# A change to a kernel

A Trainium2 kernel in raw Bass. Each change is traced through the code before it is run; then its result is given, and at the end why.

## The inputs

From the reference program:

~~~python
kernel_name = 'mk_xattn_ffn_d1_seqx_r4_41db5a'
~~~

The reference program's inputs, by name, type and shape:

~~~text
x: float32 [8, 256, 256]
ctx_1024: float32 [8, 120, 256]
mask_SxS2_bk1: bool [256, 120]
mask_BxS2_bf0: bool [8, 120]
L0_xattn_Wq: float32 [256, 256]
L0_xattn_bq: float32 [256]
L0_xattn_Wk: float32 [256, 256]
L0_xattn_bk: float32 [256]
L0_xattn_Wv: float32 [256, 256]
L0_xattn_bv: float32 [256]
L0_xattn_Wo: float32 [256, 256]
L0_xattn_bo: float32 [256]
L0_ffn_router_w: float32 [256, 8]
L0_ffn_router_b: float32 [8]
L0_ffn_expert_w: float32 [8, 256, 256]
L0_ffn_expert_b: float32 [8, 256]
~~~

## The kernel

This version passes the check below. Parts that the changes do not touch are left out, as marked.

~~~python
from contextlib import ExitStack
import concourse.bass as bass
from concourse import mybir
F32 = mybir.dt.float32
F32R = mybir.dt.float32r
BF16 = mybir.dt.bfloat16
U8 = mybir.dt.uint8
U32 = mybir.dt.uint32
I32 = mybir.dt.int32
ALU = mybir.AluOpType
ACT = mybir.ActivationFunctionType
AX_X = mybir.AxisListType.X
P = 128
BIG = float(2 ** 100)
EPS = 1e-5
def xattn_moe_kernel(nc, x, ctx_in, attn_mask, key_mask, Wq, Wk, Wv, Wo, bq_bk, bv, bo,
                     router_w, router_b, expert_w, expert_b, out):
    B, T, D = x.shape
    S = key_mask.shape[0] - 8
    E = router_w.shape[1]
    H = 16
    DK = D // H
    SCALE = 1.0 / float(DK) ** 0.5
    KC = D // P
    TH = T // P
    G = 4
    NQ = H // G
    NP = TH * 2
    NF = 8
    NT = B * TH
    M0 = 8
    SB = B - 2
    NS = SB * TH
    NB = NS + E - 1
    EP = E // 2
    NU = TH * EP
    HR = 8
    CW = D + 4
# ... lines 39 to 45 stand in the diff
    with es:
        def sb(name, shape, dt=F32):
            return es.enter_context(nc.sbuf_tensor(name, shape, dt))
# ... lines 49 to 52 left out
        idm = sb("idm", [P, S], BF16)
        sel = sb("sel", [P, M0, S], BF16)
        ind8 = sb("ind8", [P, 8])
        ind = sb("ind", [P, 2])
        iota8 = sb("iota8", [P, E])
        mhalf = sb("mhalf", [P, TH])
        w_nat = sb("w_nat", [P, 4, KC, D])
# ... lines 60 to 72 left out
        am8 = sb("am8", [P, T], U8)
        kp8 = sb("kp8", [P, B], U8)
        amf = sb("amf", [P, T], BF16)
        kpf = sb("kpf", [P, B])
# ... lines 77 to 89 left out
        kH = sb("kH", [P, KC, S], F32R)
        kL = sb("kL", [P, 2, KC, S])
        kbH = sb("kbH", [P, 3, KC, 2, S], F32R)
        kbL = sb("kbL", [P, 3, KC, 2, S], F32R)
        va = sb("va", [S, 3, H, 2, DK])
        nm = sb("nm", [P, 2, TH, KC, M0], BF16)
        tT = sb("tT", [P, B, KC, T], BF16)
# ... lines 97 to 143 left out
        ebn = sb("ebn", [33, E, D])
        ebp = sb("ebp", [33, E, D], F32R)
# ... lines 146 to 171 left out
        NLATE = 13
        S_ = {}
        def s(name):
            if name not in S_:
# ... lines 176 to 186 stand in the diff
        ITER = range(-1, B + 2)
        def hidden_buf(b):
            return (xH, xL) if b == B - 1 else (hH, hL)
        UB = [(OV, PJ)[n % 2] for n in range(NU)] + [(OV, PJ, TR)[n % 3] for n in range(NU)]
        def unit(u):
            b, n = SB + u // NU, u % NU
# ... lines 193 to 198 left out
        def _(sp):
# ... lines 200 to 204 left out
            sp.dma_start(am8[:, :], attn_mask).then_inc(s("d_mk"), 16)
            sp.dma_start(kp8[:, :], key_mask).then_inc(s("d_mk"), 16)
# ... lines 207 to 215 left out
            sp.dma_start(ebn[0:1, :, :], expert_b.rearrange("(o e) d -> o e d", o=1)).then_inc(s("d_eb"), 16)
            sp.dma_start(ebn[32:33, :, :], expert_b.rearrange("(o e) d -> o e d", o=1)).then_inc(s("d_eb"), 16)
            sp.wait_ge(s("c_dve"), 2)
            sp.dma_start(rows_d.rearrange("(e r) d -> r e d", e=E)[0:P],
                         zer[:, :].unsqueeze(1).to_broadcast([P, E, CW])).then_inc(s("d_z"), 16)
            sp.wait_ge(s("g_e"), EP)
# ... lines 222 to 227 left out
            sp.wait_ge(s("g_e"), KC * EP)
            sp.wait_ge(s("v_be"), 2)
# ... lines 230 to 233 left out
            for t in range(NS, NT):
                sp.wait_ge(s("v_dn"), (t // TH - SB) * NU + (EP - 1) * TH + t % TH + 1)
# ... lines 236 to 240 left out
        def _(pool):
# ... lines 242 to 251 left out
            pool.affine_select(out=idm[:, :], in_=idm[:, :], compare_op=ALU.not_equal, fill=1.0,
                               base=-M0, pattern=[[-1, S]], channel_multiplier=1).then_inc(c, 1)
# ... lines 254 to 256 left out
            pool.tensor_copy(sel[:, :, :], idm[:, :].unsqueeze(1).to_broadcast([P, M0, S])).then_inc(c, 1)
# ... lines 258 to 260 left out
            pool.affine_select(out=sel[:, :, :], in_=sel[:, :, :], compare_op=ALU.not_equal, fill=1.0,
                               base=0, pattern=[[-1, M0], [0, S]], channel_multiplier=1).then_inc(c, 1)
            def late_constants():
# ... lines 264 to 279 left out
                pool.memset(ebp[:, :, :].bitcast(F32), 0.0).then_inc(n, 1)
                pool.wait_ge(n, NLATE - 2)
# ... lines 282 to 290 left out
            def add_bo(b):
# ... lines 292 to 294 left out
                pool.tensor_tensor(xr[:, tiles(b), 0:D], xr[:, tiles(b), 0:D], bo_b[:, :].unsqueeze(1).to_broadcast([P, TH, D]),
                                   ALU.add).then_inc(s("g_xbo"), 1)
            def rsqrt2(b):
                pool.wait_ge(s("v_ve2"), b + 1)
                pool.tensor_tensor(xr[:, tiles(b), C_RS], ve2[:, :], mhalf[:, :], ALU.pow).then_inc(s("g_r2"), 1)
# ... lines 300 to 305 stand in the diff
                                            xr[:, t, :], None).then_inc(s("d_sc"), 16)
            def store_block(j):
                pool.wait_ge(s("v_by"), j + 1)
# ... lines 309 to 324 stand in the diff
                pool.tensor_copy(eH[:, k, e0:e0 + 2, :], e_nat[:, e0:e0 + 2, :]).then_inc(s("g_eH"), 1)
                pool.wait_ge(s("g_eH"), n + 1)
                pool.tensor_tensor(eL[:, k, e0:e0 + 2, :], e_nat[:, e0:e0 + 2, :],
                                   eH[:, k, e0:e0 + 2, :].bitcast(F32), ALU.subtract).then_inc(s("g_e"), 1)
            def ctx_split(b):
                if b >= 3:
                    pool.wait_ge(s("p_v"), b - 2)
                pool.tensor_copy(cH[:, b % 3, :, :], ctxs[:, b, :, :]).then_inc(s("g_cH"), 1)
# ... lines 333 to 394 stand in the diff
            return range(max(sum(table[B + 1], [])) + 1, n)
        RT_LG = RT[:, 256:256 + TH * E].rearrange("p (h e) -> p h e", h=TH)
        RT_RK = RT[:, 272:272 + TH * E].rearrange("p (h e) -> p h e", h=TH)
        RT_TOT = RT[:, 288:288 + E]
        RTb = RT[:, 0:KC * T // 2].bitcast(BF16).rearrange("p (c t) -> p c t", c=KC)
        @block.tensor
        def _(pe):
# ... lines 402 to 413 left out
            def a_keys(b):
                pe.wait_ge(s("v_cL") if b == 0 else s("g_cL"), max(b, 1))
                for m in range(KC):
                    t = three(PJ[:, m * S:(m + 1) * S],
                              (lambda k: wH[:, 1, k, m * P:(m + 1) * P], lambda k: wL[:, 1, k, m * P:(m + 1) * P]),
                              (lambda k: cH[:, b % 3, k, :], lambda k: cL[:, b % 3, k, :]))
                t.then_inc(s("p_k"), 1)
            def a_values(b):
                if b == 0:
                    pe.wait_ge(s("v_w"), 3)
# ... lines 424 to 429 left out
            def a_queries(b):
                pe.wait_ge(s("v_xL"), b + 1)
                if b == 0:
                    pe.wait_ge(s("v_w"), 2)
                for m in range(KC):
                    t = three(PJk[:, m, :],
                              (lambda k: wH[:, 0, k, m * P:(m + 1) * P], lambda k: wL[:, 0, k, m * P:(m + 1) * P]),
                              (lambda k: xH[:, k, :], lambda k: xL[:, k, :]))
                t.then_inc(s("p_q"), 1)
# ... lines 439 to 446 stand in the diff
                    if n >= 1:
                        pe.wait_ge(s("v_mx"), 2 * n - 1 + rr)
                    pe.matmul(MX[rr][:, 0:G * S], tT[:, b, 0, h * P:(h + 1) * P],
                              idm[:, :].unsqueeze(1).to_broadcast([P, G, S]), start=True, stop=False)
                for c in range(KC):
                    for rr in range(2):
                        rows = tile_row(2 * rp + rr)
                        t = pe.matmul(MX[rr][:, c * 2 * S:(c + 1) * 2 * S], qH[rows, b % 3, c, h * P:(h + 1) * P],
                                      kbH[rows, b % 3, c, :, :], start=False, stop=(c == KC - 1))
                        if c == KC - 1:
                            t.then_inc(s("p_mx"), 1)
            def turn_max(b):
                pe.wait_ge(s("v_mx"), 2 * NP * (b + 1))
                for c in range(KC):
                    for h in range(TH):
                        t = pe.transpose(RTb[0:M0, c, h * P:(h + 1) * P], nm[:, b % 2, h, c, :], identb[:, :])
                t.then_inc(s("p_T"), 1)
            def st(b, g):
                n = NQ * b + g
# ... lines 466 to 472 stand in the diff
                        pe.wait_ge(s("a_exp"), 2 * n - 1 + rr)
                    pe.matmul(ST[rr][0:S, :], sel[:, 2 * (2 * rp + rr) + e, :], tT[:, b, :, :], start=True, stop=False)
                for c in range(KC):
                    for n3, (kb, q) in enumerate(((kbH, qH), (kbL, qH), (kbH, qL))):
                        for rr in range(2):
                            rows = tile_row(2 * rp + rr)
                            t = pe.matmul(ST[rr][0:S, c * T:(c + 1) * T], kb[rows, b % 3, c, e, :], q[rows, b % 3, c, :],
                                          start=False, stop=(c == KC - 1 and n3 == 2))
                            if c == KC - 1 and n3 == 2:
                                t.then_inc(s("p_st"), 1)
            def pv(b, g):
# ... lines 484 to 486 left out
                if g % 2 == 0 and n:
                    pe.wait_ge(s("a_ov"), 2 * b + g // 2)
# ... lines 489 to 492 left out
            def c_out_turn(b):
                pe.wait_ge(s("a_ov"), 2 * b + 2)
# ... lines 495 to 516 left out
            def c_logits(b):
# ... lines 518 to 520 left out
                if b > SB:
                    pe.wait_ge(s("v_acc"), b - SB)
# ... lines 523 to 527 left out
            def r_ranks(b):
                pe.wait_ge(s("v_oh"), b + 1)
                if b >= 1:
                    pe.wait_ge(s("v_slot"), b)
                for h in range(TH):
                    t = TH * b + h
                    pe.matmul(RT_RK[:, h, :], utri[:, :], oh[:, t, :], start=True, stop=False)
                    m = pe.matmul(RT_RK[:, h, :], onesb[:, :], cum[:, t, :], start=False, stop=True)
                if b == SB - 1:
                    m = pe.matmul(RT_TOT, onesb[:, :], cum[:, NS, :], start=True, stop=True)
                m.then_inc(s("p_rk"), 1)
            def r_gates_turn(b):
                pe.wait_ge(s("v_dsp"), b - SB + 1)
                if b > SB:
                    pe.wait_ge(s("v_acc"), b - SB)
                for h in range(TH):
                    t = pe.transpose(RT[0:E, h * P:(h + 1) * P], dsp[:, b % 2, h, :], identf[:, :])
                t.then_inc(s("p_dT"), 1)
            def r_bias(b):
                pe.wait_ge(s("a_dT"), b - SB + 1)
                for h in range(TH):
                    t = pe.matmul(RTk[:, h, :], dT[:, h * P:(h + 1) * P], eb[:, :], start=True, stop=True)
                t.then_inc(s("p_bs"), 1)
            experts = {}
            def load_experts(js):
                for j in js:
                    if j == 0:
                        pe.wait_ge(s("v_be"), 1)
                    if j < NB:
                        experts[j] = pe.value_load(be[0:1, j:j + 1], min_val=0, max_val=E - 1)
            def block_step(j):
                if j < NB:
                    pe.wait_ge(s("a_hb"), j + 1)
                    if j == 0:
                        pe.wait_ge(s("v_mx"), 2 * NP * B)
                    if j >= 2:
                        pe.wait_ge(s("v_bL"), j - 1)
                    for k in range(KC):
                        t = pe.transpose(TURN[j % 2][:, k * P:(k + 1) * P], hnb[:, j % 2, k * P:(k + 1) * P], identf[:, :])
                    t.then_inc(s("p_bT"), 1)
                if j >= 2:
                    m = j - 2
                    e = experts.pop(m)
# ... lines 571 to 577 stand in the diff
                    prod = PROD[m % 2].rearrange("p (o d) -> p o d", o=1)
                    pe.matmul(prod, oner[:, :], ebp[:, bass.ds(e, 1), :], start=True, stop=False)
                    for k in range(KC):
# ... lines 581 to 583 left out
                    t.then_inc(s("p_by"), 1)
            def dense_unit(u):
                b, p, h, bank = unit(u)
                if u == 0:
                    pe.wait_ge(s("g_e"), KC * EP)
                if u % NU == 0:
                    pe.wait_ge(s("v_hL"), b + 1)
                if u == 0:
                    pe.wait_ge(s("a_ov"), 2 * B)
                if bank is PJ:
                    pe.wait_ge(s("v_x1"), B)
                if bank is TR:
                    pe.wait_ge(s("v_hL"), B)
                before = [w for w in range(u) if UB[w] is bank]
                if before:
                    pe.wait_ge(s("v_dn"), before[-1] + 1)
                hi, lo = hidden_buf(b)
                three(bank[:, :].rearrange("p (e d) -> p e d", e=2),
                      (lambda k: hi[:, k, h * P:(h + 1) * P], lambda k: lo[:, k, h * P:(h + 1) * P]),
                      (lambda k: eH[:, k, 2 * p:2 * p + 2, :], lambda k: eL[:, k, 2 * p:2 * p + 2, :])).then_inc(s("p_dn"), 1)
            def read(name, b, per=1):
                if 0 <= b < B:
                    pe.wait_ge(s(name), per * (b + 1))
            def keep_warm(n):
                for _ in range(n):
                    pe.matmul(ST[0][:, :], warm[:, 0:P], warm[:, :], start=True, stop=True)
            pe.wait_ge(s("c_warm"), 1)
            keep_warm(18)
            pe.wait_ge(s("v_w"), 1)
            a_keys(0)
            pe.wait_ge(s("c_pool"), NCONST)
            a_x_turn(0)
            keep_warm(6)
# ... lines 617 to 622 stand in the diff
                for f in range(NF):
# ... lines 624 to 633 stand in the diff
                        if isS:
                            st(i, 0)
                    if f == 1:
                        if isM:
                            mx(M, 0)
                        if isA:
                            read("v_hL", R)
# ... lines 641 to 660 stand in the diff
                            read("v_va", A)
                            if isC:
# ... lines 663 to 670 stand in the diff
                        if isC:
                            read("v_xL", A)
                            c_norm_turn(C)
# ... lines 674 to 679 stand in the diff
                        if isS:
                            pv(i, 1)
                        if isC:
# ... lines 683 to 708 stand in the diff
                    for j in at(STEPS, i, f):
                        block_step(j)
            for j in left(STEPS, NB + 2):
                block_step(j)
            for u in left(DENSE, 2 * NU):
                dense_unit(u)
        @block.scalar
        def _(act):
            def block_part(j):
                if j < NB:
                    act.wait_ge(s(f"d_hb{j % HR}"), 16 * (j // HR + 1))
                    if j >= 2:
                        act.wait_ge(s("p_bT"), j - 1)
                    act.activation(hnb[:, j % 2, :], hb[:, j % HR, 0:D], ACT.Identity, scale=hb[:, j % HR, C_RS:C_RS + 1],
                                   bias=hb[:, j % HR, C_NB:C_NB + 1]).then_inc(s("a_hb"), 1)
                if 1 <= j <= NB:
                    m = j - 1
                    act.wait_ge(s("p_bT"), m + 1)
                    if m >= 3:
                        act.wait_ge(s("p_by"), m - 2)
# ... lines 729 to 734 stand in the diff
                        act.wait_ge(s("p_pv"), n - 1)
                    act.activation(pr[:, (2 * g + rr) % PR, :, :], ST[rr][0:S, :], ACT.Exp, scale=SCALE).then_inc(s("a_exp"), 1)
            def out_copy(b, half):
                act.wait_ge(s("p_pv"), 4 * b + 2 * half + 2)
                if b >= 1:
                    act.wait_ge(s("p_ot"), TH * b)
                act.activation(ou[:, 2 * half:2 * half + 2, :], OVg, ACT.Copy).then_inc(s("a_ov"), 1)
            def keys_high(b):
# ... lines 743 to 749 stand in the diff
            def x_high(b):
                act.wait_ge(s("p_xT"), b + 1)
                if b >= 1:
                    act.wait_ge(s("p_q"), b)
                act.activation(xH[:, :, :], TR[:, :], ACT.Copy).then_inc(s("a_xH"), 1)
            def queries_high(b):
                act.wait_ge(s("p_q"), b + 1)
                for m in range(KC):
                    act.activation(qH[:, b % 3, m, :], PJk[:, m, :], ACT.Identity,
                                   bias=bqk[:, 0, m:m + 1]).then_inc(s("a_qH"), 1)
            def gate_exp(b):
                act.wait_ge(s("v_lc"), b + 1)
                act.activation(le[:, :, :], lc[:, :, :], ACT.Exp).then_inc(s("a_le"), 1)
            def norm_high(b):
# ... lines 764 to 766 left out
                act.activation(oH[:, :, :], TR[:, :], ACT.Copy).then_inc(s("a_onH"), 1)
            def hidden_high(b):
# ... lines 769 to 771 left out
                act.activation(hidden_buf(b)[0][:, :, :], TR[:, :], ACT.Copy).then_inc(s("a_hH"), 1)
            def max_copy(b):
                act.wait_ge(s("p_T"), b + 1)
                act.activation(tT[0:M0, b, :, :], RTb[0:M0], ACT.Copy).then_inc(s("a_T"), 1)
            def hidden(b):
# ... lines 777 to 779 left out
                for h in range(TH):
                    t = TH * b + h
                    a = act.activation(hn[:, h, :], xr[:, t, 0:D], ACT.Identity, scale=xr[:, t, C_RS:C_RS + 1],
                                       bias=xr[:, t, C_NB:C_NB + 1])
                a.then_inc(s("a_hn"), 1)
            def gates_copy(b):
                act.wait_ge(s("p_dT"), b - SB + 1)
# ... lines 787 to 797 stand in the diff
                act.activation(wH[:, i, :, :], w_nat[:, i, :, :], ACT.Copy).then_inc(s("a_w"), 1)
            act.dma_start(w_nat[:, 1, :, :], Wk).then_inc(s("d_w1"), 16)
            act.dma_start(w_nat[:, 0, :, :], Wq).then_inc(s("d_w0"), 16)
            act.dma_start(w_nat[:, 2, :, :], Wv).then_inc(s("d_w2"), 16)
            act.dma_start(ctxs[:, 1:B, :, :], ctx_in[:, 1:B, :, :]).then_inc(s("d_c1"), 16)
# ... lines 803 to 805 left out
            act.activation(cH[:, 0, :, :], ctxs[:, 0, :, :], ACT.Copy).then_inc(s("a_cH"), 1)
            weight_high(1)
            weight_high(2)
            act.wait_ge(s("d_bqk"), 16)
# ... lines 810 to 816 stand in the diff
                isA, isM, isS, isC, isR = (0 <= n < B for n in (A, M, i, C, R))
                for f in range(NF):
                    if f == 0:
                        if isC:
                            out_copy(C, 1)
                        if isA:
                            keys_high(A)
                        if isR:
# ... lines 825 to 856 stand in the diff
                    act.activation(rH[:, :, :], r_nat[:, :, :], ACT.Copy).then_inc(s("a_r"), 1)
            for j in left(STEPS, NB + 3):
                block_part(j)
        @block.vector
        def _(v):
# ... lines 862 to 866 left out
            v.memset(warm[:, :], 1.0).then_inc(s("c_warm"), 1)
            v.memset(zer[:, 0:C_ID], 0.0)
            v.memset(zer[:, C_ID:CW].bitcast(U32), 2 * B * T).then_inc(s("c_dve"), 1)
            v.memset(va[:, :, :, 1, :], 1.0).then_inc(s("c_dve"), 1)
            v.memset(done[:, :, 0:1], 1.0).then_inc(s("c_dve"), 1)
            def ln_stats(src, stt, mvt, vet, name):
# ... lines 873 to 878 left out
                v.tensor_scalar(vet[:, :], mvt[:, :, 1], EPS, None, ALU.add).then_inc(s(name), 1)
# ... lines 880 to 884 left out
            def ln1_apply(b):
# ... lines 886 to 888 left out
                for h in range(TH):
                    i = v.tensor_scalar(xn[:, h, :], xr[:, TH * b + h, 0:D], mv1[:, h, 0:1], rs1[:, h:h + 1],
                                        ALU.subtract, ALU.mult)
                i.then_inc(s("v_xn"), 1)
# ... lines 893 to 899 stand in the diff
                                               op0=ALU.add, op1=ALU.subtract)
                i.then_inc(s("v_kL"), 1)
            def values(bn):
                v.wait_ge(s("p_v"), bn + 1)
                if bn >= 3:
                    v.wait_ge(s("p_pv"), NQ * (bn - 2))
                v.tensor_tensor(va[:, bn % 3, :, 0, :], TR[0:S, 0:D].rearrange("p (h d) -> p h d", h=H),
                                bv_b[0:S, :].rearrange("p (h d) -> p h d", h=H), ALU.add).then_inc(s("v_va"), 1)
            def empty_rows(b):
                v.wait_ge(s("v_mx"), 2 * NP * (b + 1))
                link(v.tensor_scalar(mg[:, :], nm[:, b % 2, :, 0, 0], BIG / 2, None, ALU.is_lt))
                link(v.reciprocal(mr[:, :], mg[:, :]))
                link(v.tensor_tensor(nanf[:, b % 2, :], mg[:, :], mr[:, :], ALU.mult))
            def x_low(bn):
                v.wait_ge(s("a_xH"), bn + 1)
                v.tensor_tensor(xL[:, :, :], TRk, xH[:, :, :].bitcast(F32), ALU.subtract).then_inc(s("v_xL"), 1)
            def queries_low(bn):
                pn = bn % 3
                v.wait_ge(s("a_qH"), KC * (bn + 1))
                if bn >= 3:
                    v.wait_ge(s("p_st"), 2 * NQ * (bn - 2))
                for m in range(KC):
                    i = v.scalar_tensor_tensor(out=qL[:, pn, m, :], in0=PJk[:, m, :], scalar=bqk[:, 0, m:m + 1],
                                               in1=qH[:, pn, m, :].bitcast(F32), op0=ALU.add, op1=ALU.subtract)
                i.then_inc(s("v_qL"), 1)
            def route_logits(b):
                v.wait_ge(s("p_lg"), b + 1)
                link(v.tensor_tensor(lg[:, :, :], RT_LG,
                                     rb_b[:, :].unsqueeze(1).to_broadcast([P, TH, E]), ALU.add))
                for h in range(TH):
                    i = v.max(mx8[:, h, :], lg[:, h, :])
                link(i)
                v.tensor_tensor(lc[:, :, :], lg[:, :, :], mx8[:, :, 0:1].to_broadcast([P, TH, E]),
                                ALU.subtract).then_inc(s("v_lc"), 1)
                for h in range(TH):
                    i = v.max_index(ix8[:, h, :], mx8[:, h, :], lg[:, h, :])
                link(i)
                link(v.tensor_scalar(ixf[:, :], ix8[:, :, 0], float(E - 1), None, ALU.min))
# ... lines 938 to 957 left out
            def slots(b):
                v.wait_ge(s("p_rk"), b + 1)
                link(v.tensor_tensor(rk[:, :, :], RT_RK, oh[:, tiles(b), :], ALU.mult))
                v.tensor_reduce(slot[:, tiles(b)], rk[:, :, :], AX_X, ALU.max).then_inc(s("v_slot"), 1)
# ... lines 962 to 964 left out
            def blocks():
                link(v.tensor_copy(tot[:, :], RT_TOT))
                link(v.tensor_tensor(cmpn[:, :, :], tot[:, :].unsqueeze(2).to_broadcast([P, E, NS]), j128[:, :, :], ALU.is_gt))
                link(v.tensor_reduce(nblk[:, :], cmpn[:, :, :], AX_X, ALU.add))
                link(v.tensor_tensor(trin[:, :, :], tri8[:, :, :], nblk[:, :].unsqueeze(1).to_broadcast([P, E, E]), ALU.mult))
                link(v.tensor_reduce(sbk[:, :], trin[:, :, :], AX_X, ALU.add))
                link(v.tensor_tensor(endb[:, :], sbk[:, :], nblk[:, :], ALU.add))
                v.scalar_tensor_tensor(out=first[:, :], in0=endb[:, :], scalar=-float(P), in1=tot[:, :],
                                       op0=ALU.mult, op1=ALU.add)
                link(v.tensor_tensor(done[:, :, 1:E + 1], endb[:, :].unsqueeze(1).to_broadcast([P, NB, E]),
                                     jblk[:, :].unsqueeze(2).to_broadcast([P, NB, E]), ALU.is_le))
                v.tensor_tensor(mine[:, :, :], done[:, :, 0:E], done[:, :, 1:E + 1], ALU.subtract)
                link(v.tensor_tensor(place[:, :, :], first[:, :].unsqueeze(1).to_broadcast([P, NB, E]),
                                     jrow[:, :].unsqueeze(2).to_broadcast([P, NB, E]), ALU.add))
                link(v.tensor_tensor(place[:, :, :], place[:, :, :], mine[:, :, :], ALU.mult))
                v.tensor_reduce(ra[:, :], place[:, :, :], AX_X, ALU.max).then_inc(s("v_be"), 1)
                link(v.tensor_reduce(bef[:, :], done[:, :, 1:E + 1], AX_X, ALU.add))
                v.tensor_scalar(be[:, :], bef[:, :], float(E - 1), None, ALU.min).then_inc(s("v_be"), 1)
            def maxima(b, i):
                h, rp = i // 2, i % 2
                if i == 0 and b >= 2:
                    v.wait_ge(s("p_T"), b - 1)
                for rr in range(2):
                    r = 2 * rp + rr
                    v.wait_ge(s("p_mx"), 2 * (NP * b + i) + rr + 1)
                    v.tensor_reduce(nm[:, b % 2, h, :, 2 * r:2 * r + 2],
                                    MX[rr][:, 0:G * S].rearrange("p (c e s) -> p c e s", c=KC, e=2),
                                    AX_X, ALU.max, negate=True).then_inc(s("v_mx"), 1)
# ... lines 993 to 1007 left out
            def norm_low(b):
                v.wait_ge(s("a_onH"), b + 1)
                v.tensor_tensor(oL[:, :, :], TRk, oH[:, :, :].bitcast(F32), ALU.subtract).then_inc(s("v_onL"), 1)
# ... lines 1011 to 1013 left out
                v.tensor_tensor(xr[:, tiles(b), 0:D], xr[:, tiles(b), 0:D], PJk, ALU.add).then_inc(s("v_x1"), 1)
# ... lines 1015 to 1026 left out
            def block_part(j):
                if 1 <= j <= NB:
# ... lines 1029 to 1032 left out
                    v.tensor_tensor(bL[:, m % 3, :, :], TURN[m % 2].rearrange("p (k t) -> p k t", k=KC),
                                    bH[:, m % 3, :, :].bitcast(F32), ALU.subtract).then_inc(s("v_bL"), 1)
                if j >= 3:
                    m = j - 3
                    v.wait_ge(s("p_by"), m + 1)
                    if m >= HR:
                        v.wait_ge(s(f"d_o{m % HR}"), 16 * (m // HR))
                    v.scalar_tensor_tensor(out=ob[:, m % HR, :], in0=PROD[m % 2], scalar=hb[:, m % HR, C_GATE:C_GATE + 1],
                                           in1=hb[:, m % HR, 0:D], op0=ALU.mult, op1=ALU.add).then_inc(s("v_by"), 1)
            def dense_part(u):
                b, p, h, bank = unit(u)
                v.wait_ge(s("v_dsp"), b - SB + 1)
                v.wait_ge(s("p_dn"), u + 1)
# ... lines 1046 to 1051 left out
                i.then_inc(s("v_dn"), 1)
                v.wait_ge(s("v_dn"), u + 1)
            def weight_low(n):
                i = ORDER[n]
                v.wait_ge(s("a_w"), n + 1)
                v.tensor_tensor(wL[:, i, :, :], w_nat[:, i, :, :], wH[:, i, :, :].bitcast(F32), ALU.subtract).then_inc(s("v_w"), 1)
# ... lines 1058 to 1060 left out
            v.tensor_tensor(cL[:, 0, :, :], ctxs[:, 0, :, :], cH[:, 0, :, :].bitcast(F32), ALU.subtract).then_inc(s("v_cL"), 1)
            v.wait_ge(s("c_pool"), NCONST)
            v.tensor_reduce(ind[:, :], ind8[:, :].rearrange("p (r e) -> p e r", e=2), AX_X, ALU.add).then_inc(s("c_dve"), 1)
# ... lines 1064 to 1072 left out
            for i in ITER:
                A, M, C, R = i + 2, i + 1, i - 1, i - 2
                isA, isM, isS, isC, isR = (0 <= n < B for n in (A, M, i, C, R))
                for f in range(NF):
                    if f == 0:
                        if isA:
                            ln1_stats(A)
                        if isA:
                            keys_low(A)
                        if isR:
                            hidden_low(R)
                    if f == 1:
                        if isM:
                            maxima(M, 0)
# ... lines 1087 to 1136 stand in the diff
                        block_part(j)
                if i == -1:
                    v.wait_ge(s("a_r"), 1)
                    v.tensor_tensor(rL[:, :, :], r_nat[:, :, :], rH[:, :, :].bitcast(F32), ALU.subtract).then_inc(s("v_r"), 1)
            for j in left(STEPS, NB + 3):
                block_part(j)
            for u in left(SUMS, 2 * NU):
# ... lines 1144 to 1147 left out
def _layouts(np, inputs):
    i = {n.replace("L0_xattn_", "").replace("L0_ffn_", ""): np.asarray(a) for n, a in inputs.items()}
    D, H = i["Wq"].shape[0], 16
# ... lines 1151 to 1154 left out
    B, S = ctx.shape[1:]
# ... lines 1156 to 1182 left out
~~~

## The check

Each version is built for the chip and then run in the instruction-level simulator with its race detector on. The run must end, and the outputs must be finite and agree with the reference within bounds. A version can fail by a data race, a semaphore race, a deadlock, NaN or inf, wrong values, a read of memory that it has not written, or a refusal by the build. The simulator fills memory that was never written with NaN and refuses most reads of bytes that still belong to an earlier tile.

## Change 1, to the kernel above

~~~diff
--- before.py
+++ after.py
@@ -39,7 +39,7 @@
     C_RS, C_NB, C_GATE, C_ID = D, D + 1, D + 2, D + 3
     CAPR = P + NS * P
     U0 = CAPR // P
-    EARLY = 5
+    EARLY = 6
     es = ExitStack()
     rows_d = nc.dram_tensor("rows_by_expert", [E * CAPR, CW], F32).ap()
     out_rows = out.rearrange("b t d -> (b t) d")
@@ -176,11 +176,11 @@
                 S_[name] = sem(name)
             return S_[name]
         for n in ("d_w0 d_w1 d_w2 d_w3 d_e d_bqk d_mk d_bias d_z d_c0 d_c1 d_out d_sc "
-                  "c_pool c_late c_warm c_dve p_dn v_dn a_T a_dT a_w v_w g_eH g_e g_mk g_tT g_cH g_cL g_kbH g_kbL "
+                  "c_pool c_late c_warm c_dve p_dn v_dn a_T a_dT a_w v_w g_eH g_e a_mk g_cH g_cL a_kbH a_kbL "
                   "g_r1 g_r2 p_xT p_q p_k p_v p_st p_pv p_mx p_T p_ot p_on p_op p_hT p_lg p_dT p_bs "
                   "a_tT a_xH a_qH a_cH a_kH a_exp a_onH a_hH a_hn a_le "
                   "v_ve1 v_xn v_xL v_qL v_cL v_kL v_va v_mx v_on v_onL v_x1 v_ve2 v_nb v_hL v_lc v_oh v_dsp v_acc "
-                  "a_ov g_xbo a_r v_r p_rk v_slot v_be d_eb g_eb a_hb p_bT a_bH v_bL p_by v_by "
+                  "a_ov g_xbo a_r v_r p_rk v_slot v_be d_eb a_eb v_eb a_hb p_bT a_bH v_bL p_by v_by "
                   "dve").split() + [f"d_x{b}" for b in range(B)] + [f"d_hb{i}" for i in range(HR)] + [f"d_o{i}" for i in range(HR)]:
             s(n)
         block = es.enter_context(nc.Block())
@@ -300,6 +300,7 @@
             def scatter(b):
                 if b == 0:
                     pool.wait_ge(s("d_z"), 16)
+                    pool.wait_ge(s("c_late"), NLATE)
                 pool.wait_ge(s("v_slot"), b + 1)
                 for t in range(TH * b, TH * b + TH):
                     pool.indirect_dma_start(rows_d, bass.IndirectOffsetOnAxis(ap=slot[:, t:t + 1], axis=0),
@@ -309,16 +310,6 @@
                 pool.indirect_dma_start(out_rows, bass.IndirectOffsetOnAxis(
                     ap=hb[:, j % HR, C_ID:C_ID + 1].bitcast(U32), axis=0), ob[:, j % HR, :], None,
                     bounds_check=B * T - 1, oob_is_err=False).then_inc(s(f"d_o{j % HR}"), 16)
-            def split_expert_bias():
-                pool.wait_ge(s("d_eb"), 32)
-                pool.wait_ge(s("g_e"), 4)
-                pool.tensor_copy(ebp[0:1, :, :], ebn[0:1, :, :]).then_inc(s("g_eb"), 1)
-                pool.wait_ge(s("g_eb"), 1)
-                pool.tensor_copy(ebp[32:33, :, :], ebn[32:33, :, :]).then_inc(s("g_eb"), 1)
-                pool.wait_ge(s("g_eb"), 2)
-                pool.tensor_tensor(ebp[32:33, :, :], ebn[32:33, :, :], ebp[32:33, :, :].bitcast(F32),
-                                   ALU.subtract).then_inc(s("g_eb"), 1)
-                pool.wait_ge(s("g_eb"), 3)
             def split_experts(n):
                 k, e0 = n // EP, 2 * (n % EP)
                 pool.wait_ge(s("d_e"), 16 * (k + 1))
@@ -333,62 +324,38 @@
                 pool.wait_ge(s("g_cH"), b)
                 pool.tensor_tensor(cL[:, b % 3, :, :], ctxs[:, b, :, :], cH[:, b % 3, :, :].bitcast(F32),
                                    ALU.subtract).then_inc(s("g_cL"), 1)
-            def mask_table(b):
-                pool.tensor_scalar(tT[:, b, :, :], amf[:, :].unsqueeze(1).to_broadcast([P, KC, T]),
-                                   kpf[:, b:b + 1], None, ALU.add).then_inc(s("g_tT"), 1)
-            def keys_masked(b):
-                pool.wait_ge(s("a_kH"), KC * (b + 1))
-                if b >= 3:
-                    pool.wait_ge(s("p_st"), 2 * NQ * (b - 2))
-                both = ind[:, :].unsqueeze(2).to_broadcast([P, 2, S])
-                for m in range(KC):
-                    a = pool.tensor_tensor(kbH[:, b % 3, m, :, :],
-                                           kH[:, m, :].bitcast(F32).unsqueeze(1).to_broadcast([P, 2, S]), both, ALU.mult)
-                a.then_inc(s("g_kbH"), 1)
-                pool.wait_ge(s("v_kL"), b + 1)
-                for m in range(KC):
-                    a = pool.tensor_tensor(kbL[:, b % 3, m, :, :],
-                                           kL[:, b % 2, m, :].unsqueeze(1).to_broadcast([P, 2, S]), both, ALU.mult)
-                a.then_inc(s("g_kbL"), 1)
             rsqrt1(0)
-            pool.wait_ge(s("c_dve"), 4)
-            keys_masked(0)
             pool.wait_ge(s("d_c1"), 16)
             ctx_split(1)
-            pool.wait_ge(s("g_mk"), 2)
-            mask_table(1)
             add_bo(0)
             for i in ITER:
                 A, M, C = i + 2, i + 1, i - 1
                 if A < B:
                     rsqrt1(A)
-                    keys_masked(A)
+                if i + 2 < B - 1:
+                    ctx_split(i + 3)
+                if A < B:
                     add_bo(A)
-                if i + 2 < B - 1:
-                    mask_table(i + 3)
-                    ctx_split(i + 3)
                 if i == -1:
                     late_constants()
                 for n in {-1: [0, 1], 0: [2, 3], 1: [4], 2: [5], 3: [6], 4: [7]}.get(i, []):
                     split_experts(n)
-                if i == 0:
-                    pool.wait_ge(s("c_late"), NLATE)
-                    split_expert_bias()
                 if i == B:
                     for j in range(EARLY):
                         store_block(j)
+                if 0 <= i - 2 < SB:
+                    scatter(i - 2)
                 if 0 <= C < B:
                     rsqrt2(C)
-                if 0 <= i - 2 < SB:
-                    scatter(i - 2)
             for j in range(EARLY, NB):
                 store_block(j)
-        STEPS = {B: [[], [0], [1, 2], [3, 4], [5, 6], [7, 8], [9, 10], [11, 12]],
-                 B + 1: [[13, 14], [15, 16], [17], [18], [19], [20], [], []]}
-        DENSE = {B + 1: [[], [], [0], [1], [2], [3], [4], [5]]}
-        SUMS = {B + 1: [[], [], [], [0], [1], [2], [3], [4, 5]]}
-        LOADS = {B: [[0, 1, 2], [3, 4], [5, 6], [7, 8], [9, 10], [11, 12], [13, 14], [15, 16]],
-                 B + 1: [[17, 18], [], [], [], [], [], [], []]}
+        STEPS = {B: [[0], [1, 2], [3, 4], [5, 6], [7, 8], [9, 10], [11, 12], [13, 14]],
+                 B + 1: [[15, 16], [17, 18], [19], [20], [], [], [], []]}
+        DENSE = {B: [[], [], [], [], [], [], [], [0]],
+                 B + 1: [[1], [2], [3, 4], [5, 6], [7], [8], [9], [10]]}
+        SUMS = {B + 1: [[0], [1], [2], [3, 4], [5, 6], [7], [8], [9]]}
+        LOADS = {B: [[0, 1], [2, 3], [4, 5], [6, 7], [8, 9], [10, 11], [12, 13], [14, 15]],
+                 B + 1: [[16, 17, 18], [], [], [], [], [], [], []]}
         def at(table, i, f):
             return table[i][f] if i in table else []
         def left(table, n):
@@ -439,8 +406,8 @@
             def mx(b, i):
                 h, rp = i // 2, i % 2
                 if i == 0:
-                    pe.wait_ge(s("g_kbH"), b + 1)
-                    pe.wait_ge(s("g_tT") if b else s("a_tT"), max(b, 1))
+                    pe.wait_ge(s("a_kbH"), b + 1)
+                    pe.wait_ge(s("a_tT"), b + 1)
                     pe.wait_ge(s("a_qH"), KC * (b + 1))
                 n = NP * b + i
                 for rr in range(2):
@@ -466,7 +433,7 @@
                 rp, e = g // 2, g % 2
                 if g == 0:
                     pe.wait_ge(s("a_T"), b + 1)
-                    pe.wait_ge(s("g_kbL"), b + 1)
+                    pe.wait_ge(s("a_kbL"), b + 1)
                     pe.wait_ge(s("v_qL"), b + 1)
                 for rr in range(2):
                     if n >= 1:
@@ -571,7 +538,9 @@
                     pe.wait_ge(s("v_bL"), m + 1)
                     if m == 0:
                         pe.wait_ge(s("a_exp"), 2 * NQ * B)
-                        pe.wait_ge(s("g_eb"), 3)
+                        pe.wait_ge(s("a_eb"), 2)
+                        pe.wait_ge(s("v_eb"), 1)
+                        pe.wait_ge(s("c_late"), NLATE)
                         pe.wait_ge(s("g_e"), KC * EP)
                     if m >= 2:
                         pe.wait_ge(s("v_by"), m - 1)
@@ -617,6 +586,8 @@
             read("v_kL", 0)
             a_queries(0)
             a_values(0)
+            read("v_qL", 0)
+            a_keys(1)
             for i in ITER:
                 A, M, C, R = i + 2, i + 1, i - 1, i - 2
                 isA, isM, isS, isC, isR = (0 <= n < B for n in (A, M, i, C, R))
@@ -624,10 +595,6 @@
                     if f == 0:
                         if isC:
                             pv(C, 3)
-                        if isA:
-                            read("v_x1", R)
-                            read("v_qL", M)
-                            a_keys(A)
                         if isR:
                             read("v_onL", R)
                             c_hidden_turn(R)
@@ -641,20 +608,21 @@
                             read("v_xL", M)
                             read("v_va", M)
                             a_values(A)
-                        if i == -1:
-                            keep_warm(2)
                         if isR:
                             if R == 0:
                                 pe.wait_ge(s("v_r"), 1)
                             c_logits(R)
                     if f == 2:
+                        if i == -1:
+                            mx(M, 1)
+                            keep_warm(2)
                         if isC:
                             c_out_turn(C)
                         if isS:
                             st(i, 1)
                     if f == 3:
                         if isM:
-                            mx(M, 1)
+                            mx(M, 1 if i >= 0 else 2)
                         if isS:
                             pv(i, 0)
                         if isA:
@@ -663,8 +631,10 @@
                                 pe.wait_ge(s("v_on"), TH * C + 1)
                             a_x_turn(A)
                         if i == -1:
-                            mx(M, 2)
-                            keep_warm(3)
+                            mx(M, 3)
+                            keep_warm(4)
+                            turn_max(M)
+                            keep_warm(2)
                     if f == 4:
                         if isS:
                             st(i, 2)
@@ -674,6 +644,10 @@
                         if isA:
                             read("v_kL", A)
                             a_queries(A)
+                        if isR and R < SB:
+                            r_ranks(R)
+                        if isR and R >= SB:
+                            r_gates_turn(R)
                     if f == 5:
                         if isM and i >= 0:
                             mx(M, 2)
@@ -683,26 +657,22 @@
                             read("v_qL", A)
                             c_project(C)
                         if isR and R >= SB:
-                            r_gates_turn(R)
+                            r_bias(R)
                     if f == 6:
                         if isS:
                             st(i, 3)
-                        if isR and R < SB:
-                            r_ranks(R)
-                        if isM:
+                        if isM and i >= 0:
                             mx(M, 3)
-                        if i == -1:
-                            keep_warm(4)
-                        if isR and R >= SB:
-                            r_bias(R)
                     if f == 7:
                         if isS:
                             pv(i, 2)
-                        if isM:
+                        if A + 1 < B:
+                            read("v_x1", C)
+                            read("v_qL", A)
+                            a_keys(A + 1)
+                        if isM and i >= 0:
                             read("v_slot", R)
                             turn_max(M)
-                        if i == -1:
-                            keep_warm(3)
                     for u in at(DENSE, i, f):
                         dense_unit(u)
                     load_experts(at(LOADS, i, f))
@@ -729,6 +699,8 @@
                     act.activation(bH[:, m % 3, :, :], TURN[m % 2], ACT.Copy).then_inc(s("a_bH"), 1)
             def exp(b, g):
                 n = NQ * b + g
+                if n == 0:
+                    act.wait_ge(s("v_w"), 4)
                 for rr in range(2):
                     act.wait_ge(s("p_st"), 2 * n + rr + 1)
                     if n >= 2 and rr == 0:
@@ -743,7 +715,6 @@
                 act.wait_ge(s("p_k"), b + 1)
                 if b >= 1:
                     act.wait_ge(s("v_kL"), b)
-                    act.wait_ge(s("g_kbH"), b)
                 for m in range(KC):
                     act.activation(kH[:, m, :], PJ[:, m * S:(m + 1) * S], ACT.Identity,
                                    bias=bqk[:, 1, m:m + 1]).then_inc(s("a_kH"), 1)
@@ -787,11 +758,32 @@
                 act.activation(dT[:, :], RT[0:E, 0:T], ACT.Copy).then_inc(s("a_dT"), 1)
             def masks():
                 act.wait_ge(s("d_mk"), 32)
-                act.activation(amf[:, :], am8[:, :], ACT.Copy, scale=-BIG).then_inc(s("g_mk"), 1)
-                act.activation(kpf[:, :], kp8[:, :], ACT.Copy, scale=-BIG).then_inc(s("g_mk"), 1)
-                act.wait_ge(s("g_mk"), 2)
-                act.activation(tT[:, 0, :, :], amf[:, :].unsqueeze(1).to_broadcast([P, KC, T]), ACT.Identity,
-                               bias=kpf[:, 0:1]).then_inc(s("a_tT"), 1)
+                act.activation(amf[:, :], am8[:, :], ACT.Copy, scale=-BIG).then_inc(s("a_mk"), 1)
+                act.activation(kpf[:, :], kp8[:, :], ACT.Copy, scale=-BIG).then_inc(s("a_mk"), 1)
+                act.wait_ge(s("a_mk"), 2)
+                mask_table(0)
+            def mask_table(b):
+                act.activation(tT[:, b, :, :], amf[:, :].unsqueeze(1).to_broadcast([P, KC, T]), ACT.Identity,
+                               bias=kpf[:, b:b + 1]).then_inc(s("a_tT"), 1)
+            def keys_masked_high(b):
+                act.wait_ge(s("a_kH"), KC * (b + 1))
+                if b >= 3:
+                    act.wait_ge(s("p_st"), 2 * NQ * (b - 2))
+                if b == 0:
+                    act.wait_ge(s("c_dve"), 4)
+                for e in range(2):
+                    a = act.activation(kbH[:, b % 3, :, e, :], kH[:, :, :].bitcast(F32), ACT.Copy, scale=ind[:, e:e + 1])
+                a.then_inc(s("a_kbH"), 1)
+            def keys_masked_low(b):
+                act.wait_ge(s("v_kL"), b + 1)
+                for e in range(2):
+                    a = act.activation(kbL[:, b % 3, :, e, :], kL[:, b % 2, :, :], ACT.Copy, scale=ind[:, e:e + 1])
+                a.then_inc(s("a_kbL"), 1)
+            def split_expert_bias():
+                act.wait_ge(s("d_eb"), 32)
+                act.wait_ge(s("c_late"), NLATE)
+                act.activation(ebp[0:1, :, :], ebn[0:1, :, :], ACT.Copy).then_inc(s("a_eb"), 1)
+                act.activation(ebp[32:33, :, :], ebn[32:33, :, :], ACT.Copy).then_inc(s("a_eb"), 1)
             def weight_high(n):
                 i = ORDER[n]
                 act.wait_ge(s(f"d_w{i}"), 16)
@@ -810,7 +802,10 @@
             keys_high(0)
             x_high(0)
             masks()
+            keys_masked_high(0)
             queries_high(0)
+            keys_masked_low(0)
+            mask_table(1)
             weight_high(3)
             for i in ITER:
                 A, M, C, R = i + 2, i + 1, i - 1, i - 2
@@ -825,32 +820,44 @@
                             hidden_high(R)
                         if isS:
                             exp(i, 0)
-                    if f == 2 and isS:
-                        exp(i, 1)
-                    if f == 3 and isA:
-                        x_high(A)
+                    if f == 1 and isA:
+                        keys_masked_high(A)
+                    if f == 2:
+                        if isS:
+                            exp(i, 1)
+                        if isA:
+                            keys_masked_low(A)
+                    if f == 3:
+                        if isR:
+                            gate_exp(R)
+                        if isA:
+                            x_high(A)
+                        if i == -1:
+                            max_copy(M)
                     if f == 4:
                         if isS:
                             exp(i, 2)
-                        if isR:
-                            gate_exp(R)
                         if isC:
                             norm_high(C)
                         if isA:
                             queries_high(A)
+                        if isR and R >= SB:
+                            gates_copy(R)
                     if f == 5:
                         if isS:
                             out_copy(i, 0)
-                        if isR and R >= SB:
-                            gates_copy(R)
                     if f == 6:
                         if isS:
                             exp(i, 3)
+                        if A + 1 < B and i >= -1:
+                            mask_table(A + 1)
                     if f == 7:
-                        if isM:
+                        if isM and i >= 0:
                             max_copy(M)
                         if isC:
                             hidden(C)
+                        if i == 0:
+                            split_expert_bias()
                     for j in at(STEPS, i, f):
                         block_part(j)
                 if i == -1:
@@ -893,7 +900,7 @@
             def keys_low(bn):
                 v.wait_ge(s("a_kH"), KC * (bn + 1))
                 if bn >= 2:
-                    v.wait_ge(s("g_kbL"), bn - 1)
+                    v.wait_ge(s("a_kbL"), bn - 1)
                 for m in range(KC):
                     i = v.scalar_tensor_tensor(out=kL[:, bn % 2, m, :], in0=PJ[:, m * S:(m + 1) * S],
                                                scalar=bqk[:, 1, m:m + 1], in1=kH[:, m, :].bitcast(F32),
@@ -1087,50 +1094,56 @@
                         if isA:
                             values(A)
                     if f == 2:
+                        if i == -1:
+                            maxima(M, 1)
                         if isA:
                             ln1_apply(A)
                         if isC:
                             normalise(C)
+                        if isR:
+                            route_logits(R)
                     if f == 3:
                         if isM:
-                            maxima(M, 1)
+                            maxima(M, 1 if i >= 0 else 2)
                         if i == -1:
-                            maxima(M, 2)
+                            maxima(M, 3)
                         if isA:
                             x_low(A)
-                        if isR:
-                            route_logits(R)
-                    if f == 4:
-                        if isC:
-                            norm_low(C)
-                        if isA:
-                            queries_low(A)
-                    if f == 5:
-                        if isM and i >= 0:
-                            maxima(M, 2)
                         if isR:
                             if R == 0:
                                 v.wait_ge(s("c_late"), NLATE)
                             route_choice(R)
-                    if f == 6:
+                    if f == 4:
+                        if isC:
+                            norm_low(C)
+                        if isA:
+                            queries_low(A)
+                        if isR and R < SB:
+                            slots(R)
+                    if f == 5:
+                        if isM and i >= 0:
+                            maxima(M, 2)
+                        if R == SB - 1:
+                            blocks()
                         if i == -1:
                             weight_low(3)
+                    if f == 6:
                         if isC:
                             residual(C)
-                        if isM:
+                        if isM and i >= 0:
                             maxima(M, 3)
-                        if isR and R < SB:
-                            slots(R)
-                        if R == SB - 1:
-                            blocks()
-                    if f == 7:
                         if isR and R >= SB:
                             add_bias(R)
                             v.wait_ge(s("v_acc"), R - SB + 1)
+                    if f == 7:
                         if isC:
                             hidden_offset(C)
                         if isM:
                             empty_rows(M)
+                        if i == 0:
+                            v.wait_ge(s("a_eb"), 2)
+                            v.tensor_tensor(ebp[32:33, :, :], ebn[32:33, :, :], ebp[32:33, :, :].bitcast(F32),
+                                            ALU.subtract).then_inc(s("v_eb"), 1)
                     for u in at(SUMS, i, f):
                         dense_part(u)
                     for j in at(STEPS, i, f):
~~~

### Trace

1. Hunks in order.
   - `EARLY` goes from 5 to 6.
   - Semaphores `g_mk g_kbH g_kbL g_tT g_eb` give way to `a_mk a_kbH a_kbL a_eb v_eb`.
   - `scatter(0)` gains a `c_late` wait.
   - Pool loses the expert-bias split, `mask_table` and `keys_masked`. `ctx_split` goes ahead of `add_bo`, and `scatter` ahead of `rsqrt2`.
   - STEPS, DENSE, SUMS and LOADS are retimed.
   - PE: `mx`, `st` and `block_step` wait on the new names. `a_keys(1)` runs before the loop and `a_keys(A+1)` at f7 (bank PJ). Turn -1's `mx`/`turn_max` come earlier, and `r_ranks`, `r_gates_turn` and `r_bias` move (bank RT).
   - ACT takes the masked keys, the mask tables and the bias copies. `exp` gets `v_w` 4. `gate_exp` and `gates_copy` move.
   - DVE: `maxima`, `route_*`, `slots`, `blocks`, `weight_low(3)` and `add_bias` move, and the bias subtract is added.

2. Sizes. LOADS names 0..18, so NB = 19. With E = 8, NS = 12 and B = 8. STEPS reaches 20 = NB+1, so PE's `left` is empty and ACT/DVE get 21. DENSE reaches 10 in B+1, so 11..15 remain. SUMS reaches 9, so 10..15 remain. Each index appears once, and DENSE 0 sits in turn 8.

3. Are the new operands legal? `kbH[:, b % 3, :, e, :]` is [P,KC,S], and so is `kH[:, :, :]`. The scale `ind[:, e:e + 1]` is a fp32 [P,1] operand; the Trainium skill (ScalarE: Activation LUTs) gives scale as an immediate or a per-partition pointer. `ind` is written by DVE with the fourth `c_dve` increment, and ACT's b == 0 branch waits for 4. The bias copies start at partitions 0 and 32. The DVE subtract has both inputs starting at partition 32. All of these are in SBUF.

4. Does `kH` get overwritten too early? `keys_high(b)` drops its `g_kbH` wait. The DVE reader is covered by `act.wait_ge(s("v_kL"), b)`. The other reader is now ACT itself: `keys_high(b)` waits `p_k` b+1, and PE issues `a_keys(b)` only after `v_qL` b from `queries_low(b-1)`, which waited for the `a_qH` of ACT's `queries_high(b-1)`, issued after `keys_masked_high(b-1)`. `kL` has two slots, and `keys_low(bn)` waits `a_kbL` bn-1, the read of bn-2.

5. `kbH`/`kbL` have three slots. For b = 3, ACT waits `p_st` 8, all eight increments of `st(0)`. The `mx(0)` matmuls precede those on PE. `keys_masked_low(3)` follows on the same queue. For b = 7 the count is 40, reached at turn 4, while the write is in turn 5. No cycle.

6. Is a mask table missing? Tables 0 and 1 come before the loop, 2 at i = -1 f6, and 7 at i = 4. `mx(b,0)` waits `a_tT` b+1. `max_copy(b)` rewrites rows 0..7 after `p_T`, hence after `mx(b)`, which waited for the table. Table 0 follows `a_mk` 2, and later tables read the same `amf`/`kpf`.

7. Bank PJ. Before the loop, `read("v_qL", 0)` closes `queries_low(0)` before `a_keys(1)`. At i = -1 f7, `a_keys(2)` waits `v_qL` 2, and `a_queries(1)` had already waited `v_kL` 2. At i = 1, PE waits `v_x1` 1 (C = 0) after `c_project(0)` at f5, then writes keys 4. DVE `residual(0)` is at f6 and needs nothing from f7. At i = 5, A+1 = 8 and no keys are issued, so p_k totals 8.
   Context: `a_keys(b)` needs `g_cL` b. Pool issues `ctx_split(i+3)` in turn i, so `a_keys(2)` gets count 2 at i = -1. `ctx_split(3)` waits `p_v` 1. This closes.
   If `c_out_turn` also uses PJ, its waits stand in omitted lines.

8. Start turn: PE runs mx(0,0), (0,1), (0,2), x turn 1, (0,3), turn_max. DVE runs maxima 0, 1, 2, 3, then `x_low(1)`. ACT runs `x_high(1)`, then `max_copy(0)`. Each consumer follows its producer.
   `weight_low(3)` now comes after maxima(0,3), so the old chain v_mx → p_T → a_T → p_st no longer covers it. The new `act.wait_ge(s("v_w"), 4)` in `exp` restores that order. DVE reaches it at i = -1 f5 needing only `a_w` 4, which ACT issues before the loop.

9. Bank RT in a middle turn, i = 3 (R = 1). `c_logits(1)` at f1; DVE reads at f2; `gate_exp` at ACT f3 after `v_lc`; `route_choice` at f3; `r_ranks(1)` at f4 waits `v_oh` 2 and `v_slot` 1; `slots` at f4; `turn_max(4)` at f7 waits `v_slot` 2. All accesses are serial.
   At i = 7, `blocks()` at f5 reads RT_TOT after slots' `p_rk` 6, with no PE write to RT left in that turn. For R = 6, `r_gates_turn` waits `v_dsp`, `r_bias` waits `a_dT`, and `add_bias` at f6 reads. Then `c_logits(7)` waits `v_acc` 1.

10. `load_experts` waits `v_be` only to 1 while `be` brings it to 2: is it unwritten? The first load is at i = 8 f0, after `c_hidden_turn(6)`, which consumes `hn` from `hidden(6)`. The bias for that comes from DVE `hidden_offset(6)` at i = 7 f7, while `blocks` is at f5. The deciding waits are partly left out, but the move makes `be` earlier, not later. Experts 0 and 1 load at f0 before steps 1 and 2 at f1, and expert m always precedes step m+2.

11. Expert bias. Pool zeroes `ebp` under `c_late`; ACT waits `d_eb` 32 and `c_late` NLATE, then writes rows 0 and 32. DVE waits `a_eb` 2. PE waits `a_eb` 2, `v_eb` 1 and `c_late`. The `c_late` wait in ACT's i = 0 f7 is met by pool's i = -1 work, and DVE's wait there follows `maxima(1,3)`, which `turn_max(1)` needs. No cycle.

12. Pool order. `scatter(R)` waits `v_slot` from DVE f4; `rsqrt2(C)` waits `v_ve2`, later in the same turn. At i = 8, stores 0..5 wait `v_by` 6, which DVE gives at step 8, f4, before `residual(7)` at f6. `ob` slots: m = 8 (step 11, f6) needs store 0, and m = 13 (step 16) needs store 5. m = 14 (i = 9 f1) needs store 6, which follows `rsqrt2(7)`. If an `hb` reload of block 14 waits for store 6, ACT needs it at i = 8 f7, after `residual(7)`. This clears if `v_ve2` is signalled with the residual; that line is left out.

13. Dense tail. Unit 0 at i = 8 f7 takes OV after `a_ov` 16 and `v_hL` 7. Unit 1 takes PJ after `v_x1` 8. Unit 4 at f2 waits `v_dn` 3; DVE gives part 2 in f2, needing unit 2 from PE f1. Units 5 and 6 need `v_dn` 4 and 5 from f3, whose products 3 and 4 came in f2. Unit 7 needs 6, unit 8 needs 7, unit 9 needs 8: all are met. Part 8 (b = 7) follows `add_bias(7)` in f6, and part 0 follows `add_bias(6)`. Block steps 17..20 between them wait only on earlier PE steps.

14. Removed pool waits. Pool no longer waits `c_dve` 4, `v_kL` or `a_kH`. Its remaining printed work does not read `ind`, `kH` or `kL`, and `rsqrt1(1)` still follows DVE's turn -1 start. Aliases in omitted allocations cannot be judged.

15. Weighing. No printed line yields a fault. The riskiest new access is the f7 write of PJ by `a_keys(A+1)`, closed by `read("v_x1", C)` and `read("v_qL", A)`. Next is the `w_nat` lifetime, closed by `v_w` 4. What risk remains is a hidden alias or a wait in omitted lines. The forecast is a pass.

Verdict before the run: it passes the check (chance of passing: 77 in 100).

### Result

The version passed the check. It also gave the right result on a Trainium2 chip.

## Why change 1 passed

A near version failed with a data race:

~~~text
RaceCondition: Single-core race (core 0)
WRITE(w_nat) without proper synchronization with prior op READ(w_nat) which is DVE instruction #45, but this WRITE is only synchronized with DVE instructions through #44.
Prior Instruction I-4107 : DVE TensorTensor wait:S[a_w]>=4 out=[dt.float32r@wL_set+1536:[[2048, 128], [1, 512]]] in=[dt.float32@w_nat_set+1536:[[2048, 128], [1, 512]], dt.float32@wH_set+1536:[[2048, 128], [1, 512]]] op=AluOpType.subtract  update:S[v_w]++1
Current Instruction I-3507 : ACT Activation wait:S[p_st]>=4 out=[dt.float32@w_nat_set+1536:[[2048, 120], [1, 512]]] in=[dt.float32@ps5_set:[[512, 120], [1, 512]], 0, 0.25, 0] func=ActivationFunctionType.Exp  update:S[a_exp]++1
~~~

From that version to this one:

~~~diff
--- before.py
+++ after.py
@@ -700,4 +700,6 @@
             def exp(b, g):
                 n = NQ * b + g
+                if n == 0:
+                    act.wait_ge(s("v_w"), 4)
                 for rr in range(2):
                     act.wait_ge(s("p_st"), 2 * n + rr + 1)
~~~

The easiest place to break was the memory of `w_nat`. The message shows the `Exp` output landing at `w_nat_set+1536`. Its wait `S[p_st]>=4` is `2 * n + rr + 1` with n = 1 and rr = 1, so slot `(2 * g + rr) % PR` is 3, and 3 × 512 = 1536. That is where `weight_low(3)` still reads `w_nat[:, i, :, :]`, waiting on `S[a_w]>=4`.

The kernel before the change had no direct wait either. At i = -1 it ran `weight_low(3)` and then `maxima(M, 3)` in f6. The eighth `v_mx` fed `turn_max`, then `a_T`, then `st(0, 0)`, so every exp followed the read. The change puts `maxima(M, 3)` in f3 and `weight_low(3)` in f5, and that chain no longer covers the read. The latest DVE wait on PE's path is likely `read("v_qL", A)` in f7, met by `queries_low(1)` in f4, just before the read; this fits "only synchronized with DVE instructions through #44".

`act.wait_ge(s("v_w"), 4)` at n = 0 waits for the fourth increment, which `weight_low(3)` itself makes. ACT is a strict FIFO, so all later exps follow. DVE needs no exp to reach that subtract, so there is no cycle. The deciding rule, from the message, is that a write must be ordered after the earlier read on another engine.

The trace in hindsight. The forecast was right. Step 8 decided it: it saw that the chain v_mx → p_T → a_T → p_st "no longer covers" the read in `weight_low(3)` and that `v_w` 4 restores the order. Step 13 has one false clause: block steps 17..20 "wait only on earlier PE steps". `block_step` waits directly on DVE's `v_bL` and `v_by` and on ACT's `a_hb`; step 20 waits `v_bL` 19. Those ran without a deadlock. Steps 7, 10, 12 and 14 left doubts resting on omitted lines: PJ in `c_out_turn`, the order behind `be`, where `v_ve2` is signalled, and hidden aliases. The pass shows none of them fails here.

To carry over. When engine work is reordered, check each read of a buffer whose bytes another engine later reuses: if its order came only from an instruction issued after it on the same queue, moving that instruction ahead means that the order has to be restored, for example by a wait on the read's own semaphore.
